# A change to a kernel

A Trainium2 kernel in raw Bass for eight cores. Each change is traced through the code before it is run; then its result is given, and at the end why.

## The inputs

From the reference program:

~~~python
kernel_name = 'mk_seq_preln_d1_jaxref_r4_9e2440'
~~~

The reference program's inputs, by name, type and shape, before any split over the cores:

~~~text
L0_attn_x: float32 [2, 1024, 512]
L0_attn_wq: float32 [512, 512]
L0_attn_wk: float32 [512, 128]
L0_attn_wv: float32 [512, 128]
L0_attn_wo: float32 [512, 512]
L0_ffn_gate_W_packed: int32 [4096, 256]
L0_ffn_gate_scales: float32 [4096, 16]
L0_ffn_up_W_packed: int32 [4096, 256]
L0_ffn_up_scales: float32 [4096, 16]
L0_ffn_down_W_packed: int32 [512, 2048]
L0_ffn_down_scales: float32 [512, 128]
~~~

## The kernel

This version passes the check below. Parts that the changes do not touch are left out, as marked.

~~~python
from contextlib import ExitStack
import concourse.bass as bass
import numpy as np
from concourse import mybir
F32 = mybir.dt.float32
F32R = mybir.dt.float32r
BF16 = mybir.dt.bfloat16
FP8 = mybir.dt.float8e5
I32 = mybir.dt.int32
U32 = mybir.dt.uint32
U8 = mybir.dt.uint8
ALU = mybir.AluOpType
ACT = mybir.ActivationFunctionType
AX_X = mybir.AxisListType.X
P = 128
CORES = 8
B, T, D = 2, 1024, 512
HEADS, KV_HEADS, HD = 16, 4, 32
REP = HEADS // KV_HEADS
KV = KV_HEADS * HD
MLP, QBLOCK = 4096, 32
DC = D // P
BANK = 512
EPS = 1e-5
MASKED = -1e30
GELU_C, GELU_A = 0.7978845608028654, 0.044715
SHARE = CORES // B
OWN = T // SHARE
OWN_TILES = OWN // P
# ... lines 30 to 44 stand in the diff
        def sem(name):
            return ctx.enter_context(nc.semaphore(name))
        def sems(prefix, names):
            return (sem(prefix + n) for n in names.split())
        def in_scope(scope):
            return lambda name, cols, dt=F32: scope.enter_context(nc.sbuf_tensor(name, [P, cols], dt))
        sb = in_scope(ctx)
        x_own = sb("x_own", OWN_TILES * D)
# ... lines 53 to 59 stand in the diff
        neg_mean = sb("neg_mean", TILES)
        var_eps = sb("var_eps", TILES)
        rstd = sb("rstd", TILES)
        minus_half = sb("minus_half", 1)
        neg_part = [sb(f"neg_part{r}", REP * OWN_TILES) for r in range(4)]
        neg_max = [sb(f"neg_max{r}", REP) for r in range(4)]
        max_parts = [sb(f"max_parts{r}", REP * 2, F32R) for r in range(4)]
        xn = [sb(f"xn{r}", D) for r in range(2)]
        lhs_hi = [sb(f"lhs_hi{r}", D, F32R) for r in range(2)]
        lhs_lo = [sb(f"lhs_lo{r}", D, F32R) for r in range(2)]
        attn = [sb(f"attn{r}", D) for r in range(OWN_TILES)]
# ... lines 71 to 73 left out
        signs = sb("signs", 3 * PADDED, U32)
        high_bits = sb("high_bits", 3 * PADDED, U32)
        values = [sb(f"values{r}", 2 * WORDS // 4, U32) for r in range(VALUES)]
        gu_s = [sb(f"gu_s{r}", D) for r in range(2)]
        dn_s = sb("dn_s", D)
        w32 = [sb(f"w32_{r}", 2 * D) for r in range(W_RING)]
# ... lines 80 to 86 stand in the diff
            q_stack = [q_stacks[u // 2][:, u % 2 * REP * P:(u % 2 + 1) * REP * P]
                       for u in range(OWN_TILES * KV_HEADS)]
            with ExitStack() as scope_a:
                sb = in_scope(scope_a)
                x_keys = sb("x_keys", KEY_TILES * D)
# ... lines 92 to 94 left out
                rope = sb("rope", TILES * ROPE_W)
# ... lines 96 to 99 left out
            with ExitStack() as scope_b:
                sb = in_scope(scope_b)
                wo_hi, wo_lo = sb("wo_hi", DC * D, F32R), sb("wo_lo", DC * D, F32R)
                with ExitStack() as scope_wo:
                    wo_raw = in_scope(scope_wo)("wo_raw", DC * D)
# ... lines 105 to 113 stand in the diff
        dn_hi = [sb(f"dn_hi{r}", 2 * D, F32R) for r in range(2)]
        dn_lo = [sb(f"dn_lo{r}", 2 * D, F32R) for r in range(2)]
        y_buf = [sb(f"y_buf{r}", 2 * OWN) for r in range(2)]
        act_hi = [sb(f"act_hi{r}", 2 * OWN, F32R) for r in range(2)]
        act_lo = [sb(f"act_lo{r}", 2 * OWN, F32R) for r in range(2)]
        psum = ctx.enter_context(nc.psum_tensor("psum", [P, 8 * BANK], F32))
        def bank(n, cols=BANK, at=0):
            return psum[:, n * BANK + at:n * BANK + at + cols]
        own_dma, rope_dma, mask_dma, wo_dma = sems("", "own_dma rope_dma mask_dma wo_dma")
        w_dma = [sem("w_kv_dma"), sem("w_q_dma")]
        keys_dma = [sem(f"keys_dma{n}") for n in range(KEY_TILES)]
        codes_dma = [sem(f"codes_dma{r}") for r in range(2)]
        gu_s_dma = [sem(f"gu_s_dma{r}") for r in range(2)]
# ... lines 127 to 143 stand in the diff
        d_gate, d_up, d_square, d_inner, d_tanh, d_gelu, d_y, d_y_hi, d_y_lo, d_down, d_sum, d_out = sems(
            "d_", "gate up square inner tanh gelu y y_hi y_lo down sum out")
        def wait(eng, semaphore, value):
            if value > 0:
                eng.wait_ge(semaphore, value)
        def f32(ap):
            return ap.bitcast(F32)
        def heads_of(ap, n):
            return ap.rearrange("p (h d) -> p h d", h=n)
# ... lines 153 to 159 left out
        def rows_of(own, n):
            return (x_own if own else x_keys)[:, n * D:(n + 1) * D]
        def rope_of(own, n):
            return (n if own else OWN_TILES + n) * ROPE_W
        def w_piece(buf, own):
            return buf[:, 0:DC * D] if own else buf[:, DC * D:DC * (D + 2 * KV)]
        def w_chunk(buf, own, c):
# ... lines 167 to 173 stand in the diff
        UNITS = OWN_TILES * KV_HEADS
        A_XN, A_XT, A_HI, A_LO, A_PROJ, A_ROPE, A_ROT, A_V = 0, 1, 1, 1, 2, 3, 3, 3
# ... lines 176 to 186 left out
        for u in range(UNITS):
            qt = unit(u)[0]
            parts, used = [], 0
            for kb in range(KEY_TILES // OWN_TILES * (qt + 1)):
                skip = max(0, STEP * (kb - KEY_TILES // OWN_TILES * qt))
                cols = REP * (P - skip)
                if used + cols > BANK:
                    chunks.append((u, tuple(parts)))
                    parts, used = [], 0
                parts.append((kb, skip, used))
                used += cols
            chunks.append((u, tuple(parts)))
        CHUNKS = len(chunks)
        FIRST = [min(j for j, (v, _) in enumerate(chunks) if v == u) for u in range(UNITS)]
        LAST = [max(j for j, (v, _) in enumerate(chunks) if v == u) for u in range(UNITS)]
        def chunk_cols(j):
# ... lines 203 to 209 stand in the diff
            piece_slot.insert(0, int(np.floor(at)))
            at -= 1 / RATES[unit(u)[0]]
        LEAD_B = -piece_slot[0]
        maxima_at = {FIRST[u] - LEAD_MAXIMA: u for u in range(UNITS)}
        C_AT, C_PROJ, C_X, C_XN, C_XT, C_LAST = 1, 3, 4, 5, 6, 7
        c_base = [LAST[(t + 1) * KV_HEADS - 1] + LAG_SCALED for t in range(OWN_TILES)]
        C_PARTS = [(0, 0, KV_HEADS, c_base[0]), (1, 0, 2, FIRST[UNITS - 1] - 1), (1, 2, 3, LAST[UNITS - 2] + LAG_SCALED),
                   (1, 3, 4, c_base[1])]
        def c_parts(j, lag):
            return [n for n, (_, _, _, at) in enumerate(C_PARTS) if at + lag == j]
# ... lines 220 to 234 left out
        items = []
        for j in SLOTS_B:
            items += [(j, "piece", n, (b_part_max, n + 1)) for n in pieces_at(j)]
            if j in maxima_at:
                items.append((j, "maxima", maxima_at[j], (b_mt_sb, maxima_at[j] + 1)))
            if j - LAG_OUT_PS in LAST:
# ... lines 241 to 247 stand in the diff
        free_banks = [(0, (a_xt_lo, TILES)), (1, (a_xt_lo, TILES)), (2, (a_rope, TILES - 1))]
        place_of, joined = {}, False
        for j, kind, n, free in items:
            if not joined and j + START_B >= SLOTS_A.stop:
                free_banks.insert(0, (7, (a_kt_sb, KEY_TILES)))
                joined = True
            place_of[kind, n] = free_banks.pop(0)
            if (kind, n) != ("c_proj", OWN_TILES - 1):
                free_banks.append((place_of[kind, n][0], free))
        def item_bank(kind, n):
# ... lines 258 to 271 stand in the diff
        def value_columns(q, m):
            return values[q % VALUES][:, m * 2 * P:(m + 1) * 2 * P].bitcast(FP8)
        def scale_columns(src, m):
            return src[:, m * 2 * P:(m + 1) * 2 * P].unsqueeze(1).broadcast_to([P, 4, 2 * P])
# ... lines 276 to 279 left out
        def weight_slot(q, m):
            return w32[weight_order(q, m) % W_RING]
# ... lines 282 to 287 left out
        GATE, UP, UNPACKED, GU_SCALES, DN_SCALES = (0, 1), 2, 3, 4, 5
        block = ctx.enter_context(nc.Block())
        @block.sync
        def _(sp):
            def load_keys(n):
                sp.dma_start(x_keys[:, n * D:(n + 1) * D], x_keys_in[n * P:(n + 1) * P, :]).then_inc(keys_dma[n], 16)
# ... lines 294 to 301 left out
            sp.dma_start(mask_q[:], mask_q_in.bitcast(BF16)).then_inc(mask_dma, 16)
            sp.dma_start(mask_k[:], mask_k_in.bitcast(BF16)).then_inc(mask_dma, 16)
            for n in range(BEFORE_OWN, KEY_TILES):
                load_keys(n)
            sp.dma_start(dn_s[:], dn_scales_in).then_inc(dn_s_dma, 16)
# ... lines 307 to 316 stand in the diff
                    sp.wait_ge(a_k_parts, KEY_TILES)
                    sp.wait_ge(a_rope, TILES)
                    sp.dma_start(wo_raw[:].rearrange("p (c n) -> p c n", c=DC),
                                 wo_in.rearrange("(c p) n -> p c n", p=P)).then_inc(wo_dma, 16)
            for t in range(OWN_TILES):
                sp.wait_ge(d_out, t + 1)
                sp.dma_start(out[t * P:(t + 1) * P, :], rows_of(True, t)).then_inc(out_dma, 16)
            sp.wait_ge(out_dma, 16 * OWN_TILES)
        @block.gpsimd
        def _(pool):
            pool.memset(minus_half[:], -0.5).then_inc(pool_consts, 1)
            pool.memset(ident[:], 0.0).then_inc(pool_consts, 1)
            pool.memset(ident_bf[:], 0.0).then_inc(pool_consts, 1)
            for r in range(2):
                pool.memset(f32(k_parts[r][:].rearrange("p (g c) -> p g c", g=KV_HEADS)[:, :, 0:HD]), 0.0
# ... lines 332 to 340 stand in the diff
                            ).then_inc(pool_consts, 1)
            for m in (ident[:], ident_bf[:]):
                pool.affine_select(out=m, in_=m, compare_op=ALU.not_equal, fill=1.0, base=0,
# ... lines 344 to 351 stand in the diff
                                   ALU.add).then_inc(veps_sem, 1)
                pool.wait_ge(veps_sem, n + 1)
                pool.tensor_tensor(rstd[:, n:n + 1], var_eps[:, n:n + 1], minus_half[:],
                                   ALU.pow).then_inc(rstd_sem, 1)
            def phase_a(j):
                if j < TILES:
                    pool.wait_ge(a_mean, j + 1)
                    pool.tensor_scalar(neg_mean[:, j:j + 1], mean_var[:, 2 * j:2 * j + 1], -1.0, None,
                                       ALU.mult).then_inc(a_neg_mean, 1)
# ... lines 361 to 369 left out
                if own is not None:
                    r, heads = i % 2, HEADS if own else KV_HEADS
                    dst = q_nat[n] if own else k_nat[n % 2]
# ... lines 373 to 390 left out
            def maximum_parts(n):
                u, _, c = pieces[n]
                maximum = maxima_of(u)[:, :, 0]
                if c > 0:
                    maximum = neg_max[u % 4][:]
                    pool.wait_ge(b_max, u - KV_HEADS + 1)
                else:
                    pool.wait_ge(b_part_max, n + 1)
                wait(pool, b_mt_ps, u - 3)
# ... lines 400 to 402 left out
                pool.tensor_tensor(both[:, :, 1], maximum, f32(both[:, :, 0]), ALU.subtract).then_inc(b_max_parts, 1)
            def phase_b(j):
                if 0 <= (c := j - WO_AT - 1) < DC:
# ... lines 406 to 416 stand in the diff
                if (t := c_tile(j, C_X)) is not None:
                    inverse_deviation(t, c_mean, c_veps, c_rstd)
# ... lines 419 to 425 left out
            pool.wait_ge(c_xt_lo, OWN_TILES)
            for i in range(GROUPS):
# ... lines 428 to 434 left out
                pool.tensor_tensor(act_lo[i % 2][:], y_buf[i % 2][:], f32(act_hi[i % 2][:]),
                                   ALU.subtract).then_inc(d_y_lo, 1)
        @block.scalar
        def _(act):
# ... lines 439 to 441 left out
            def w_high(own, c):
                act.wait_ge(w_dma[own], 16 if own else 32)
                act.activation(w_chunk(w_hi, own, c), w_chunk(w_raw, own, c), ACT.Copy).then_inc(w_hi_done[own], 1)
            def phase_a(j):
                i = j - A_V
                own, n = tile_at(i)
                if own is False:
# ... lines 449 to 455 stand in the diff
                    act.activation(k_stack[:].rearrange("p (g t) -> p g t", g=KV_HEADS)[:, :, n * P:(n + 1) * P],
                                   bank(6 + n % 2).rearrange("p (g t) -> p g t", g=KV_HEADS),
                                   ACT.Copy).then_inc(a_kt_sb, 1)
                own, n = tile_at(j - A_K_HI)
                if own is False:
                    act.wait_ge(a_rotated, j - A_K_HI + 1)
                    wait(act, a_kt_ps, n - 1)
                    slots = k_parts[n % 2][:].rearrange("p (g s d) -> p g s d", g=KV_HEADS, s=4)
                    act.activation(slots[:, :, 1:3, :], heads_of(k_nat[n % 2][:], KV_HEADS).unsqueeze(2)
                                   .broadcast_to([P, KV_HEADS, 2, HD]), ACT.Copy).then_inc(a_k_hi, 1)
# ... lines 466 to 495 left out
            def scales(q):
                act.wait_ge(gu_s_dma[q % 2], 16 * (q // 2 + 1))
                wait(act, w_full, weight_order(q - 1, 1) + 1)
                act.activation(bank(GU_SCALES), gu_s[q % 2][:], ACT.Copy, scale=CODE_SCALE).then_inc(s_scale, 1)
            def weight_high(q, m):
                act.wait_ge(w_full, weight_order(q, m) + 1)
                wait_part_free(act, q, m)
                act.activation(high_part(q, m), weight_slot(q, m)[:], ACT.Copy).then_inc(w_hi_part, 1)
            def phase_b(j):
                if 0 <= (c := j - WO_AT) < DC:
                    act.wait_ge(wo_dma, 16)
                    act.activation(wo_chunk(wo_hi, c), wo_chunk(wo_raw, c), ACT.Copy).then_inc(wo_hi_done, 1)
                if j - 1 in maxima_at:
                    u = maxima_at[j - 1]
# ... lines 510 to 542 stand in the diff
                if j in SLOTS_A:
                    phase_a(j)
# ... lines 545 to 550 stand in the diff
                if i > 0:
                    weight_high(i, 2)
# ... lines 553 to 555 left out
                wait(act, d_y_lo, i - 1)
# ... lines 557 to 560 left out
                act.activation(y[:], y[:], ACT.Tanh, scale=GELU_C * GELU_A).then_inc(d_tanh, 1)
# ... lines 562 to 569 left out
        def _(dve):
# ... lines 571 to 575 left out
            def phase_a(j):
# ... lines 577 to 585 left out
                if own is not None:
                    r, heads = i % 2, HEADS if own else KV_HEADS
                    if i == 0:
                        dve.wait_ge(rope_dma, 16)
# ... lines 590 to 598 stand in the diff
                        last = dve.scalar_tensor_tensor(
                            heads_of(dst[:, 0:heads * HD], heads), heads_of(bank(2 + r, heads * HD), heads),
                            rstd[:, i:i + 1], rope[:, at:at + HD].unsqueeze(1).broadcast_to([P, heads, HD]),
                            ALU.mult, ALU.mult)
                    last.then_inc(a_rope, 1)
                i = j - A_LO
                if 0 <= i < TILES:
                    r = i % 2
                    dve.wait_ge(a_xt_hi, i + 1)
                    dve.tensor_tensor(lhs_lo[r][:], bank(r), f32(lhs_hi[r][:]), ALU.subtract).then_inc(a_xt_lo, 1)
# ... lines 609 to 616 left out
            def row_maximum(n):
                u, h, c = pieces[n]
                if h == 0 and c == 0:
                    wait(dve, b_max_parts, u - 3)
                dve.wait_ge(b_by_query, n + 1)
                dve.tensor_reduce(maxima_of(u)[:, h:h + 1, c], bank(item_bank("piece", n)).unsqueeze(1), axis=AX_X,
                                  op=ALU.max, negate=True).then_inc(b_part_max, 1)
            def unpacking(q):
                src = packed[q % 2][:].rearrange("p (m c) -> p m c", m=3)
# ... lines 626 to 640 stand in the diff
            def unpack_low(q):
                _, low, _, b3, s3, _ = unpacking(q)
                if q >= VALUES:
                    dve.wait_ge(w_full, weight_order(q - VALUES, 2) + 1)
# ... lines 645 to 661 left out
            def full_weights(q, m):
                k = weight_order(q, m)
                dve.wait_ge(s_values, q + 1)
# ... lines 665 to 682 stand in the diff
                for n in pieces_at(j - 1):
                    row_maximum(n)
                for n in pieces_at(j - 1):
                    u, _, c = pieces[n]
# ... lines 687 to 722 stand in the diff
                    dst, hi = (b[:].rearrange("p (c t) -> p c t", c=DC)[:, :, t * P:(t + 1) * P]
                               for b in (xt_lo, xt_hi))
                    dve.tensor_tensor(dst, bank(item_bank("c_xt", t)).rearrange("p (c t) -> p c t", c=DC), f32(hi),
                                      ALU.subtract).then_inc(c_xt_lo, 1)
# ... lines 727 to 735 left out
            for i in range(GROUPS):
# ... lines 737 to 746 left out
                dve.scalar_tensor_tensor(y[:], y[:], 1.0 / GELU_A, gate, ALU.add, ALU.mult).then_inc(d_inner, 1)
# ... lines 748 to 752 left out
                dve.scalar_tensor_tensor(y[:], y[:], 1.0, gate, ALU.add, ALU.mult).then_inc(d_gelu, 1)
                if i + 3 < GROUPS:
                    unpack_high(i + 3)
                dve.wait_ge(d_gelu, i + 1)
                dve.wait_ge(d_up, i + 1)
# ... lines 758 to 770 stand in the diff
                    if lhs_low_done and k == 2 * len(chunks):
                        pe.wait_ge(*lhs_low_done)
                    mm = pe.matmul(dst, lhs(a, c), rhs(b, c), start=k == 0 and c == 0,
                                   stop=k == len(passes) - 1 and c == DC - 1)
                return mm
            def phase_a(j):
                own, n = tile_at(j - A_KT)
                if own is False:
                    pe.wait_ge(a_k_parts, n + 1)
                    wait(pe, a_kt_sb, n - 1)
                    for g in range(KV_HEADS):
                        mm = pe.matmul(bank(6 + n % 2, P, g * P), k_parts[n % 2][:, g * P:(g + 1) * P], ident_r[:],
# ... lines 783 to 785 left out
                if 0 <= i < TILES:
# ... lines 787 to 789 left out
                    for c in range(DC):
                        tr = pe.transpose(bank(r, P, c * P), xn[r][:, c * P:(c + 1) * P], ident[:])
# ... lines 792 to 794 left out
                if own is not None:
                    r, cols = i % 2, D if own else 2 * KV
# ... lines 797 to 811 left out
            def scores_by_query(n):
                u, h, c = pieces[n]
                qt, g = unit(u)
                dst = bank(item_bank("piece", n))
# ... lines 816 to 819 left out
                mm = pe.matmul(dst, q_stack[u][:, h * P:(h + 1) * P],
                               k_stack[:, g * T + c * BANK:g * T + (c + 1) * BANK], start=True, stop=not diagonal)
                if diagonal:
                    mm = pe.matmul(dst, ident_bf[:], mask_q[:], start=False, stop=True)
                mm.then_inc(b_by_query, 1)
            def scores_by_key(j):
                u, parts = chunks[j]
                qt, g = unit(u)
                if j == FIRST[u]:
                    pe.wait_ge(b_mt_sb, u + 1)
                wait(pe, b_exp, j - 1)
                for kb, skip, before in parts:
                    n = REP * (P - skip)
                    dst = bank(3 + j % 2, n, before)
                    diagonal = kb >= KEY_TILES // OWN_TILES * qt
                    mm = pe.matmul(dst.rearrange("p (h q) -> p h q", h=REP),
# ... lines 836 to 838 left out
                    if diagonal:
                        mm = pe.matmul(dst.rearrange("p (h q) -> p h q", h=REP)[:, :, 0:STEP], ident_bf[:],
                                       mask_k[:].rearrange("p (h q) -> p h q", h=REP), start=False, stop=True)
                mm.then_inc(b_by_key, 1)
# ... lines 843 to 860 stand in the diff
                    pe.wait_ge(mask_dma, 32)
                if j == 0:
                    pe.wait_ge(a_rope, TILES)
                    for half in b_qt_sb:
                        pe.wait_ge(half, PAIRS)
                    pe.wait_ge(a_kt_sb, KEY_TILES)
# ... lines 867 to 870 left out
                if j in maxima_at:
# ... lines 872 to 874 left out
                    for h in range(REP):
                        mm = pe.matmul(bank(item_bank("maxima", u), P, h * P)[0:2, :],
                                       max_parts[u % 4][:, 2 * h:2 * h + 2], ident_r[:], start=True, stop=True)
                    mm.then_inc(b_mt_ps, 1)
                if 0 <= j - LAG_PV < CHUNKS:
                    values_product(j - LAG_PV)
                if j - LAG_OUT_PS in LAST:
# ... lines 882 to 891 stand in the diff
                    wait_item_bank(pe, "c_at", n)
                    for c in groups:
                        tr = pe.transpose(bank(item_bank("c_at", n), P, c * P), attn[t][:, c * P:(c + 1) * P],
                                          ident[:])
                    tr.then_inc(c_at_ps, 1)
                for n in c_parts(j, C_PROJ):
                    t, groups, _, _ = c_groups(n)
                    pe.wait_ge(wo_lo_done, DC)
                    pe.wait_ge(c_at_hi, n + 1)
                    if groups[0] == 0:
                        wait_item_bank(pe, "c_proj", t)
                    mm = split_product(bank(item_bank("c_proj", t)),
# ... lines 904 to 906 left out
                    if groups[-1] == KV_HEADS - 1:
                        mm.then_inc(c_proj, 1)
                        if t == OWN_TILES - 1:
                            keep_warm(WARM_NORM)
                if (t := c_tile(j, C_XT)) is not None:
                    pe.wait_ge(c_xn, t + 1)
                    wait_item_bank(pe, "c_xt", t)
                    for c in range(DC):
                        tr = pe.transpose(bank(item_bank("c_xt", t), P, c * P), xn[t][:, c::DC], ident[:])
# ... lines 916 to 922 stand in the diff
                if j >= FIRST_B:
                    phase_b(j - START_B)
            pe.wait_ge(c_xt_lo, OWN_TILES)
            def gate_up(i):
                for m, done in ((0, d_gate), (1, d_up)):
                    pe.wait_ge(w_lo_part, weight_order(i, m) + 1)
                    if m == 0:
                        wait(pe, d_gelu, i - 1)
                    else:
                        wait(pe, d_y, i)
                    for e in range(2):
                        mm = split_product(
# ... lines 935 to 940 left out
            def down(i):
                pe.wait_ge(w_lo_part, weight_order(i, 2) + 1)
                pe.wait_ge(d_y_lo, i + 1)
                for t in range(OWN_TILES):
                    for e in range(2):
                        for k, (a, b) in enumerate(((0, 0), (0, 1), (1, 0))):
                            mm = pe.matmul(
# ... lines 948 to 972 left out
    codes, scales = [], []
# ... lines 974 to 987 left out
    for core in range(CORES):
# ... lines 989 to 991 left out
        mask_q = np.where(np.arange(BANK)[None, :] > own[:, None], np.float32(MASKED), np.float32(0))
# ... lines 993 to 995 left out
            "mask_q": bfloat16_bits(mask_q), "mask_k": bfloat16_bits(np.tile(mask_k, (1, REP)))})
# ... lines 997 to 1007 left out
    for core in range(CORES):
        result[core // SHARE, core % SHARE::SHARE] = r.results[core]["out"]
    return result
~~~

## The check

Each version is built for the chip and then run in the instruction-level simulator with its race detector on. The run must end, and the outputs must be finite and agree with the reference within bounds. A version can fail by a data race, a semaphore race, a deadlock, NaN or inf, wrong values, a read of memory that it has not written, or a refusal by the build. The simulator fills memory that was never written with NaN and refuses most reads of bytes that still belong to an earlier tile. The race detector takes semaphore waits and drains, with what follows from them, as order. Queue order serves between TensorE's matmuls and transposes, except in the row-tile case below; on another engine it does not order a compute instruction's write after an earlier compute instruction's read, whatever the distance. It also counts as data races, when nothing orders them, two engines on one PSUM bank and 32-partition quadrant, reads included; two matmuls from different row tiles of one tiling mode into one bank and quadrant; and two Pool instructions in which different Q7 cores both read or both write the same 16 partitions, the cores being counted from each operand's start partition. A wait on an engine's compute instruction covers its earlier compute instructions. Most reads of SBUF or PSUM bytes last written under another tensor's name are refused, padding included.

## Change 1, to the kernel above

~~~diff
--- before.py
+++ after.py
@@ -30,15 +30,14 @@
 KEY_TILES = T // P
 TILES = OWN_TILES + KEY_TILES
 STEP = P // SHARE
-VW = 2 * HD + 2
-JOINED = HD + 2
+VW, HALF_P = HD + 2, P // 2
 ROPE_W = 2 * HD
 GROUPS = QBLOCK // 2
 WORDS = 3 * D
 QUARTER = P // (D // QBLOCK)
 CODE_SCALE = float(2 ** 14)
 PADDED = P + 2
-W_RING, W_EARLY, W_AHEAD, VALUES, SBUF_SCALED = 3, 2, 2, 3, 1
+W_RING, W_EARLY, W_AHEAD, VALUES = 3, 2, 2, 3
 def block_kernel(nc, x_own_in, x_keys_in, wq_in, wk_in, wv_in, wo_in, rope_in, mask_q_in, mask_k_in, codes_in,
                  gu_scales_in, dn_scales_in, out):
     with ExitStack() as ctx:
@@ -53,7 +52,6 @@
         ident = sb("ident", P)
         ident_r = sb("ident_r", P, F32R)
         ident_bf = sb("ident_bf", P, BF16)
-        join = sb("join", JOINED)
         mask_q, mask_k = sb("mask_q", BANK, BF16), sb("mask_k", REP * STEP, BF16)
         stats = sb("stats", 2 * 6)
         mean_var = sb("mean_var", TILES * 2)
@@ -80,7 +78,7 @@
         with ExitStack() as scope_ab:
             sb = in_scope(scope_ab)
             q_nat = [sb(f"q_nat{r}", D) for r in range(OWN_TILES)]
-            v_parts = sb("v_parts", KV_HEADS * KEY_TILES * VW, F32R)
+            v_parts = sb("v_parts", KV_HEADS * KEY_TILES * HALF_P)
             k_stack = sb("k_stack", KV_HEADS * T, F32R)
             q_parts = [sb(f"q_parts{r}", 2 * REP * 4 * HD, F32R) for r in range(2)]
             q_stacks = [sb(f"q_stacks{n}", 2 * REP * P, F32R) for n in range(OWN_TILES * KV_HEADS // 2)]
@@ -105,9 +103,7 @@
                 gu_hi = [sb(f"gu_hi{r}", 4 * D, F32R) for r in range(2)]
                 gu_lo = [sb(f"gu_lo{r}", 4 * D, F32R) for r in range(2)]
                 probs = [sb(f"probs{r}", BANK) for r in range(4)]
-                probs_hi = [sb(f"probs_hi{r}", BANK, F32R) for r in range(4)]
-                probs_lo = [sb(f"probs_lo{r}", BANK, F32R) for r in range(4)]
-                out_t = [sb(f"out_t{r}", BANK) for r in range(2)]
+                out_t = [sb(f"out_t{r}", 2 * P) for r in range(2)]
                 inv_sum = sb("inv_sum", REP)
                 xt_hi, xt_lo = sb("xt_hi", DC * OWN, F32R), sb("xt_lo", DC * OWN, F32R)
         sb = in_scope(ctx)
@@ -127,17 +123,17 @@
         dn_s_dma, out_dma = sems("", "dn_s_dma out_dma")
         w_hi_done, w_lo_done = ([sem(f"w_{part}_{n}_done") for n in ("kv", "q")] for part in ("hi", "lo"))
         pool_consts, wo_hi_done, wo_lo_done = sems("", "pool_consts wo_hi_done wo_lo_done")
-        a_stats, a_mean, a_neg_mean, a_veps, a_rstd, a_xn, a_xt_ps, a_xt_hi, a_xt_lo, a_proj, a_v_hi, a_rope, \
+        a_stats, a_mean, a_neg_mean, a_veps, a_rstd, a_xn, a_xt_ps, a_xt_hi, a_xt_lo, a_proj, a_v, a_rope, \
             a_rotated, a_k_hi, a_k_parts, a_kt_ps, a_kt_sb = sems(
-                "a_", "stats mean neg_mean veps rstd xn xt_ps xt_hi xt_lo proj v_hi rope "
+                "a_", "stats mean neg_mean veps rstd xn xt_ps xt_hi xt_lo proj v rope "
                       "rotated k_hi k_parts kt_ps kt_sb")
         b_q_hi, b_q_parts, b_qt_ps, b_by_query, b_part_max, b_max, b_max_hi, b_max_parts, b_mt_ps, b_mt_sb, \
-            b_by_key, b_exp, b_hi, b_lo, b_pv, b_out_sb, b_out_ps, b_inv, b_scaled = sems(
-                "b_", "q_hi q_parts qt_ps by_query part_max max max_hi max_parts mt_ps mt_sb by_key exp hi lo pv "
-                      "out_sb out_ps inv scaled")
+            b_by_key, b_exp, b_pv, b_out_sb, b_out_ps, b_inv, b_scaled = sems(
+                "b_", "q_hi q_parts qt_ps by_query part_max max max_hi max_parts mt_ps mt_sb by_key exp pv out_sb "
+                      "out_ps inv scaled")
         b_qt_sb = [sem(f"b_qt_sb{r}") for r in range(2)]
-        c_at_ps, c_at_hi, c_at_lo, c_proj, c_x, c_stats, c_mean, c_veps, c_rstd, c_xn, c_xt_ps, c_xt_hi, c_xt_lo = sems(
-            "c_", "at_ps at_hi at_lo proj x stats mean veps rstd xn xt_ps xt_hi xt_lo")
+        c_at_ps, c_at_hi, c_at_lo, c_proj, c_x, c_kept, c_stats, c_mean, c_veps, c_rstd, c_xn, c_xt_ps, c_xt_hi, c_xt_lo = sems(
+            "c_", "at_ps at_hi at_lo proj x kept stats mean veps rstd xn xt_ps xt_hi xt_lo")
         s_packed, s_low_bits, s_low, s_high_bits, s_values, s_scale, s_dn_scale = sems(
             "s_", "packed low_bits low high_bits values scale dn_scale")
         w_full, w_hi_part, w_lo_part = sems("w_", "full hi_part lo_part")
@@ -167,7 +163,7 @@
             cols = D if own else 2 * KV
             return w_piece(buf, own)[:, c * cols:(c + 1) * cols]
         def v_part(t, at, cols):
-            return v_parts[:].rearrange("p (g t c) -> p g t c", g=KV_HEADS, c=VW)[:, :, t, at:at + cols]
+            return v_parts[:].rearrange("p (g t c) -> p g t c", g=KV_HEADS, c=HALF_P)[:, :, t, at:at + cols]
         def queries_of(pair):
             qt, g = unit(2 * pair)
             return heads_of(q_nat[qt][:, g * P:(g + 2) * P], 2 * REP)
@@ -203,7 +199,7 @@
             kb, skip, before = chunks[j][1][-1]
             return before + REP * (P - skip)
         pieces = [(u, h, c) for u in range(UNITS) for h in range(REP) for c in range(unit(u)[0] + 1)]
-        LEAD_MAXIMA, LAG_PV, LAG_OUT_SB, LAG_OUT_PS, LAG_SCALED = 2, 3, 4, 5, 6
+        LEAD_MAXIMA, LAG_PV, LAG_OUT_SB, LAG_OUT_PS, LAG_SCALED = 2, 2, 3, 4, 5
         RATES = (3, 1.143)
         piece_slot, at = [], FIRST[-1] - LEAD_MAXIMA - 2 + 1e-6
         for u, _, _ in reversed(pieces):
@@ -241,7 +237,7 @@
                 u = LAST.index(j - LAG_OUT_PS)
                 items.append((j, "out", u, (b_scaled, u + 1)))
             items += [(j, "c_at", n, (c_at_lo, n + 1)) for n in c_parts(j, C_AT)]
-            items += [(j, "c_proj", C_PARTS[n][0], (c_x, C_PARTS[n][0] + 1)) for n in c_parts(j, C_PROJ)
+            items += [(j, "c_proj", C_PARTS[n][0], (c_kept, C_PARTS[n][0] + 1)) for n in c_parts(j, C_PROJ)
                       if C_PARTS[n][1] == 0]
             if (t := c_tile(j, C_XT)) is not None:
                 items.append((j, "c_xt", t, (c_xt_lo, t + 1)))
@@ -258,14 +254,12 @@
             return place_of[kind, n][0]
         def wait_item_bank(eng, kind, n):
             eng.wait_ge(*place_of[kind, n][1])
-        PACK_AT = {-4: 0, -3: 1, c_base[-1] + C_AT: 2, c_base[-1] + C_PROJ: 3}
-        UNPACK_AT = {6: 0, CHUNKS + 1: 1, c_base[-1] + C_LAST: 2}
-        SCALES_AT = CHUNKS + 1
-        W_FULL_AT = {16: (0, 0), 22: (0, 1), CHUNKS + 2: (1, 0), c_base[-1] + C_AT + 1: (1, 1),
-                     c_base[-1] + C_XN: (0, 2)}
+        PACK_AT = {-4: 0, -3: 1, 20: 2, c_base[-1] + C_PROJ: 3}
+        UNPACK_AT = {5: 0, 14: 1, 25: 2}
+        W_FULL_AT = {12: (0, 0), 17: (0, 1), 22: (1, 0), 27: (1, 1), 32: (0, 2)}
         W_HI_PART_AT = {s + 1: v for s, v in W_FULL_AT.items()}
         W_LO_PART_AT = {s + 2: v for s, v in W_FULL_AT.items()}
-        WARM_START, WARM_NORM, WARM_SPLIT = 8, 30, 12
+        WARM_START, WARM_NORM, WARM_SPLIT = 8, 14, 6
         WO_AT = 6
         def wo_chunk(buf, c):
             return buf[:, c * D:(c + 1) * D]
@@ -307,10 +301,10 @@
             for q in range(GROUPS):
                 wait(sp, s_packed, q - 1)
                 sp.dma_start(codes[q % 2][:], codes_in[q]).then_inc(codes_dma[q % 2], 16)
-                if 0 <= q - 2 < SBUF_SCALED:
+                if 0 <= q - 2 < W_EARLY:
                     sp.wait_ge(w_full, weight_order(q - 2, 1) + 1)
                 else:
-                    wait(sp, s_scale, q - 2 - SBUF_SCALED + 1)
+                    wait(sp, s_scale, q - 2 - W_EARLY + 1)
                 sp.dma_start(gu_s[q % 2][:], gu_scales_in[q]).then_inc(gu_s_dma[q % 2], 16)
                 if q == 1:
                     sp.wait_ge(a_kt_sb, KEY_TILES)
@@ -332,9 +326,9 @@
                             ).then_inc(pool_consts, 1)
                 pool.memset(f32(q_parts[r][:].rearrange("p (h c) -> p h c", h=2 * REP)[:, :, 0:HD]), 0.0
                             ).then_inc(pool_consts, 1)
-            ones = v_parts[:].rearrange("p (b c) -> p b c", c=VW)
-            pool.memset(f32(ones[:, :, 2 * HD:2 * HD + 1]), 1.0).then_inc(pool_consts, 1)
-            pool.memset(f32(ones[:, :, 2 * HD + 1:VW]), 0.0).then_inc(pool_consts, 1)
+            ones = v_parts[:].rearrange("p (b c) -> p b c", c=HALF_P)
+            pool.memset(ones[:, :, HD:HD + 1], 1.0).then_inc(pool_consts, 1)
+            pool.memset(ones[:, :, HD + 1:HALF_P], 0.0).then_inc(pool_consts, 1)
             pool.wait_ge(pool_consts, 9)
             for r in range(2):
                 pool.memset(f32(k_parts[r][:].rearrange("p (g c) -> p g c", g=KV_HEADS)[:, :, 0:2]), 1.0
@@ -344,8 +338,6 @@
                                    pattern=[[-1, P]], channel_multiplier=1).then_inc(pool_consts, 1)
             pool.wait_ge(pool_consts, 13)
             pool.tensor_copy(ident_r[:], ident[:]).then_inc(pool_consts, 1)
-            pool.tensor_tensor(join[:, 0:HD], ident[:, 0:HD], ident[:, HD:2 * HD], ALU.add).then_inc(pool_consts, 1)
-            pool.tensor_copy(join[:, HD:JOINED], ident[:, 2 * HD:VW]).then_inc(pool_consts, 1)
             def inverse_deviation(n, mean_sem, veps_sem, rstd_sem):
                 pool.wait_ge(mean_sem, n + 1)
                 pool.tensor_scalar(var_eps[:, n:n + 1], mean_var[:, 2 * n + 1:2 * n + 2], EPS, None,
@@ -406,11 +398,6 @@
                     pool.wait_ge(wo_hi_done, c + 1)
                     pool.tensor_tensor(wo_chunk(wo_lo, c), wo_chunk(wo_raw, c), f32(wo_chunk(wo_hi, c)),
                                        ALU.subtract).then_inc(wo_lo_done, 1)
-                if 0 <= j - 2 < CHUNKS:
-                    n, r = chunk_cols(j - 2), (j - 2) % 4
-                    pool.wait_ge(b_hi, j - 1)
-                    pool.tensor_tensor(probs_lo[r][:, 0:n], probs[r][:, 0:n], f32(probs_hi[r][:, 0:n]),
-                                       ALU.subtract).then_inc(b_lo, 1)
                 for n in pieces_at(j - 1):
                     if last_piece(n):
                         maximum_parts(n)
@@ -449,7 +436,7 @@
                     act.wait_ge(a_rstd, i + 1)
                     act.wait_ge(a_proj, i + 1)
                     act.activation(v_part(n, 0, HD), heads_of(bank(2 + i % 2, KV, KV), KV_HEADS),
-                                   ACT.Copy, scale=rstd[:, i:i + 1]).then_inc(a_v_hi, 1)
+                                   ACT.Copy, scale=rstd[:, i:i + 1]).then_inc(a_v, 1)
                 own, n = tile_at(j - A_KT_SB)
                 if own is False:
                     act.wait_ge(a_kt_ps, n + 1)
@@ -510,33 +497,30 @@
                     act.wait_ge(b_mt_ps, u + 1)
                     act.activation(q_stack[u][0:2, :], bank(item_bank("maxima", u))[0:2, :],
                                    ACT.Copy).then_inc(b_mt_sb, 1)
-                if 0 <= j - 1 < CHUNKS:
-                    n, r = chunk_cols(j - 1), (j - 1) % 4
-                    act.wait_ge(b_exp, j)
-                    wait(act, b_pv, j - 4)
-                    act.activation(probs_hi[r][:, 0:n], probs[r][:, 0:n], ACT.Copy).then_inc(b_hi, 1)
                 if 0 <= j < CHUNKS:
                     n = chunk_cols(j)
                     act.wait_ge(b_by_key, j + 1)
-                    wait(act, b_lo, j - 3)
+                    wait(act, b_pv, j - 3)
                     act.activation(probs[j % 4][:, 0:n], bank(3 + j % 2, n), ACT.Exp).then_inc(b_exp, 1)
+                if j - LAG_OUT_SB in LAST:
+                    u = LAST.index(j - LAG_OUT_SB)
+                    act.wait_ge(b_pv, LAST[u] + 1)
+                    wait(act, b_out_ps, u - 1)
+                    act.activation(out_t[u % 2][:], bank(5 + u % 2, 2 * P), ACT.Copy).then_inc(b_out_sb, 1)
                 for n in c_parts(j, C_AT):
                     t, _, at, cols = c_groups(n)
                     act.wait_ge(c_at_ps, n + 1)
                     act.activation(lhs_hi[t][:, at:at + cols], bank(item_bank("c_at", n), cols, at),
                                    ACT.Copy).then_inc(c_at_hi, 1)
                 if (t := c_tile(j, C_XT)) is not None:
+                    act.wait_ge(c_xn, t + 1)
+                    act.activation(rows_of(True, t), bank(item_bank("c_proj", t)), ACT.Copy).then_inc(c_kept, 1)
                     act.wait_ge(c_xt_ps, t + 1)
                     act.activation(xt_hi[:].rearrange("p (c t) -> p c t", c=DC)[:, :, t * P:(t + 1) * P],
                                    bank(item_bank("c_xt", t)).rearrange("p (c t) -> p c t", c=DC),
                                    ACT.Copy).then_inc(c_xt_hi, 1)
                 if j in PACK_AT:
                     pack(PACK_AT[j])
-                if j == SCALES_AT:
-                    scales(1)
-                    act.wait_ge(dn_s_dma, 16)
-                    act.wait_ge(b_out_sb, UNITS - 1)
-                    act.activation(bank(DN_SCALES), dn_s[:], ACT.Copy, scale=CODE_SCALE).then_inc(s_dn_scale, 1)
                 if j in W_HI_PART_AT:
                     weight_high(*W_HI_PART_AT[j])
             for j in SLOTS:
@@ -545,6 +529,8 @@
                 if j >= FIRST_B:
                     phase_b(j - START_B)
             act.wait_ge(c_xt_lo, OWN_TILES)
+            act.wait_ge(dn_s_dma, 16)
+            act.activation(bank(DN_SCALES), dn_s[:], ACT.Copy, scale=CODE_SCALE).then_inc(s_dn_scale, 1)
             scales(W_AHEAD)
             for i in range(GROUPS):
                 y = y_buf[i % 2]
@@ -590,9 +576,7 @@
                     dve.wait_ge(a_rstd, i + 1)
                     dve.wait_ge(a_proj, i + 1)
                     if not own:
-                        dve.wait_ge(a_v_hi, n + 1)
-                        dve.scalar_tensor_tensor(v_part(n, HD, HD), heads_of(bank(2 + r, KV, KV), KV_HEADS),
-                                                 rstd[:, i:i + 1], f32(v_part(n, 0, HD)), ALU.mult, ALU.subtract)
+                        dve.wait_ge(a_v, n + 1)
                     wait(dve, a_rotated, i - 1)
                     for which, dst in enumerate((by_cos[r], by_sin[r])):
                         at = rope_of(own, n) + which * HD
@@ -626,15 +610,13 @@
                 low, high = (values[q % VALUES][:].rearrange("p (m n c) -> p m n c", m=3, n=2)[:, :, n]
                              for n in range(2))
                 b3, s3, h3 = (t[:].rearrange("p (m c) -> p m c", m=3)[:, :, 0:P] for t in (bits, signs, high_bits))
-                if q >= SBUF_SCALED:
+                if q > W_EARLY:
                     s3 = h3 = bank(UNPACKED, WORDS // 4).bitcast(U32).rearrange("p (m c) -> p m c", m=3)
                 return src, low, high, b3, s3, h3
             def unpack_low_bits(q):
                 src, _, _, b3, s3, _ = unpacking(q)
                 dve.wait_ge(s_packed, q + 1)
                 wait(dve, s_values, q)
-                if q == SBUF_SCALED:
-                    dve.wait_ge(b_exp, CHUNKS)
                 dve.tensor_scalar(s3, src, 4, 0x80808080, ALU.logical_shift_left, ALU.bitwise_and)
                 dve.tensor_scalar(b3, src, 1, 0x0E0E0E0E, ALU.logical_shift_left,
                                   ALU.bitwise_and).then_inc(s_low_bits, 1)
@@ -665,18 +647,24 @@
                 wait(dve, w_lo_part, k - W_RING + 1)
                 values4 = value_columns(q, m).rearrange("p (n c) -> p n c", n=4)
                 dst = weight_slot(q, m)[:].rearrange("p (n c) -> p n c", n=4)
-                if m == 2:
+                if (q, m) == (0, 2):
+                    dve.wait_ge(dn_s_dma, 16)
+                    dve.scalar_tensor_tensor(
+                        weight_slot(q, m)[:].rearrange("p (n c) -> p n c", n=2),
+                        value_columns(q, m).rearrange("p (n c) -> p n c", n=2), CODE_SCALE,
+                        dn_s[:].unsqueeze(1).broadcast_to([P, 2, D]), ALU.mult, ALU.mult).then_inc(w_full, 1)
+                elif m == 2:
                     dve.wait_ge(s_dn_scale, 1)
                     dve.tensor_tensor(
                         weight_slot(q, m)[:].rearrange("p (n c) -> p n c", n=2),
                         value_columns(q, m).rearrange("p (n c) -> p n c", n=2),
                         bank(DN_SCALES).unsqueeze(1).broadcast_to([P, 2, D]), ALU.mult).then_inc(w_full, 1)
-                elif q < SBUF_SCALED:
+                elif q < W_EARLY:
                     dve.wait_ge(gu_s_dma[q % 2], 16)
                     dve.scalar_tensor_tensor(dst, values4, CODE_SCALE, scale_columns(gu_s[q % 2], m), ALU.mult,
                                              ALU.mult).then_inc(w_full, 1)
                 else:
-                    dve.wait_ge(s_scale, q - SBUF_SCALED + 1)
+                    dve.wait_ge(s_scale, q - W_EARLY + 1)
                     dve.tensor_tensor(dst, values4, scale_columns(bank(GU_SCALES), m),
                                       ALU.mult).then_inc(w_full, 1)
             def phase_b(j):
@@ -687,36 +675,32 @@
                     if last_piece(n) and c > 0:
                         dve.wait_ge(b_part_max, n + 1)
                         dve.tensor_reduce(neg_max[u % 4][:], maxima_of(u), axis=AX_X, op=ALU.min).then_inc(b_max, 1)
-                if j - LAG_OUT_SB in LAST:
-                    u = LAST.index(j - LAG_OUT_SB)
-                    dve.wait_ge(b_pv, LAST[u] + 1)
-                    wait(dve, b_out_ps, u - 1)
-                    dve.tensor_copy(out_t[u % 2][0:VW, :], bank(5 + u % 2)[0:VW, :]).then_inc(b_out_sb, 1)
                 if j - LAG_SCALED in LAST:
                     u = LAST.index(j - LAG_SCALED)
                     qt, g = unit(u)
-                    sums = bank(item_bank("out", u), REP * JOINED).rearrange("p (h c) -> p h c", h=REP)
-                    inv = inv_sum[:].unsqueeze(2).broadcast_to([P, REP, HD])
-                    dst = heads_of(attn[qt][:, g * P:(g + 1) * P], REP)
+                    sums = bank(item_bank("out", u), 2 * P).rearrange("p (b a c) -> p a b c", b=2, a=2)
+                    inv = inv_sum[:].rearrange("p (a b) -> p a b", a=2)
+                    dst = attn[qt][:, g * P:(g + 1) * P].rearrange("p (a b d) -> p a b d", a=2, b=2)
                     dve.wait_ge(b_out_ps, u + 1)
                     wait(dve, b_scaled, u)
-                    dve.reciprocal(inv_sum[:], sums[:, :, HD]).then_inc(b_inv, 1)
+                    dve.reciprocal(inv, sums[:, :, :, HD]).then_inc(b_inv, 1)
                     dve.wait_ge(b_inv, u + 1)
-                    dve.tensor_tensor(dst, sums[:, :, 0:HD], inv, ALU.mult).then_inc(b_scaled, 1)
+                    dve.tensor_tensor(dst, sums[:, :, :, 0:HD], inv.unsqueeze(3).broadcast_to([P, 2, 2, HD]),
+                                      ALU.mult).then_inc(b_scaled, 1)
                 for n in c_parts(j, C_AT):
                     t, _, at, cols = c_groups(n)
                     dve.wait_ge(c_at_hi, n + 1)
                     dve.tensor_tensor(lhs_lo[t][:, at:at + cols], bank(item_bank("c_at", n), cols, at),
                                       f32(lhs_hi[t][:, at:at + cols]), ALU.subtract).then_inc(c_at_lo, 1)
                 if (t := c_tile(j, C_X)) is not None:
-                    x = rows_of(True, t)
+                    x = bank(item_bank("c_proj", t))
                     dve.wait_ge(c_proj, t + 1)
-                    dve.tensor_tensor(x, x, bank(item_bank("c_proj", t)), ALU.add).then_inc(c_x, 1)
+                    dve.tensor_tensor(x, rows_of(True, t), x, ALU.add).then_inc(c_x, 1)
                     dve.wait_ge(c_x, t + 1)
                     moments(x, t, c_stats, c_mean)
                 if (t := c_tile(j, C_XN)) is not None:
                     dve.wait_ge(c_rstd, t + 1)
-                    dve.tensor_scalar(xn[t][:], rows_of(True, t), mean_var[:, 2 * t:2 * t + 1], rstd[:, t:t + 1],
+                    dve.tensor_scalar(xn[t][:], bank(item_bank("c_proj", t)), mean_var[:, 2 * t:2 * t + 1], rstd[:, t:t + 1],
                                       ALU.subtract, ALU.mult).then_inc(c_xn, 1)
                 if (t := c_tile(j, C_LAST)) is not None:
                     dve.wait_ge(c_xt_hi, t + 1)
@@ -758,13 +742,14 @@
                 dve.scalar_tensor_tensor(y[:], y[:], 0.5, up, ALU.mult, ALU.mult).then_inc(d_y, 1)
             for t in range(OWN_TILES):
                 dve.wait_ge(d_sum, t + 1)
+                dve.wait_ge(c_kept, t + 1)
                 dve.tensor_tensor(rows_of(True, t), rows_of(True, t), bank(6 + t), ALU.add).then_inc(d_out, 1)
         @block.tensor
         def _(pe):
-            pe.wait_ge(pool_consts, 16)
+            pe.wait_ge(pool_consts, 14)
             def keep_warm(n):
                 for _ in range(n):
-                    pe.matmul(bank(6, P), ident_r[:], ident_r[:], start=True, stop=True)
+                    pe.matmul(bank(6), ident_bf[:], mask_q[:], start=True, stop=True)
             def split_product(dst, lhs, rhs, lhs_low_done=None, chunks=range(DC)):
                 passes = [(0, b, c) for c in chunks for b in range(2)] + [(1, 0, c) for c in chunks]
                 for k, (a, b, c) in enumerate(passes):
@@ -843,18 +828,18 @@
             def values_product(j):
                 u, parts = chunks[j]
                 g = unit(u)[1]
-                acc = bank(5 + u % 2)[0:VW, :].rearrange("p (h q) -> p h q", h=REP)
+                acc = bank(5 + u % 2, 2 * P).rearrange("p (h q) -> p h q", h=2)
                 if j == FIRST[u]:
                     wait(pe, b_out_sb, u - 1)
-                pe.wait_ge(b_lo, j + 1)
+                pe.wait_ge(b_exp, j + 1)
                 for kb, skip, before in parts:
                     n = REP * (P - skip)
-                    at = (g * KEY_TILES + kb) * VW
-                    for k, part in enumerate((probs_hi, probs_lo)):
-                        mm = pe.matmul(acc[:, :, skip:], v_parts[:, at:at + VW],
-                                       part[j % 4][:, before:before + n].rearrange("p (h q) -> p h q", h=REP),
-                                       start=kb == 0 and k == 0,
-                                       stop=j == LAST[u] and (kb, skip, before) == parts[-1] and k == 1)
+                    at = (g * KEY_TILES + kb) * HALF_P
+                    heads = probs[j % 4][:, before:before + n].rearrange("p (h q) -> p h q", h=REP)
+                    for half in range(2):
+                        mm = pe.matmul(acc[half * HALF_P:(half + 1) * HALF_P, :, skip:], v_parts[:, at:at + HALF_P],
+                                       heads[:, 2 * half:2 * half + 2, :], start=kb == 0,
+                                       stop=j == LAST[u] and (kb, skip, before) == parts[-1])
                 mm.then_inc(b_pv, 1)
             def phase_b(j):
                 if j == -LEAD_B:
@@ -882,10 +867,10 @@
                     u = LAST.index(j - LAG_OUT_PS)
                     pe.wait_ge(b_out_sb, u + 1)
                     wait_item_bank(pe, "out", u)
-                    for h in range(REP):
-                        mm = pe.matmul(bank(item_bank("out", u), JOINED, h * JOINED),
-                                       out_t[u % 2][0:VW, h * P:(h + 1) * P], join[0:VW, :], start=True, stop=True)
-                    mm.then_inc(b_out_ps, 1)
+                    for b in range(2):
+                        tr = pe.transpose(bank(item_bank("out", u), P, b * P), out_t[u % 2][:, b * P:(b + 1) * P],
+                                          ident[:])
+                    tr.then_inc(b_out_ps, 1)
                 for n in c_parts(j, C_AT):
                     t, groups, _, _ = c_groups(n)
                     pe.wait_ge(b_scaled, t * KV_HEADS + groups[-1] + 1)
@@ -916,7 +901,6 @@
                     tr.then_inc(c_xt_ps, 1)
                     if t == OWN_TILES - 1:
                         keep_warm(WARM_SPLIT)
-            keep_warm(WARM_START)
             for j in SLOTS:
                 if j in SLOTS_A:
                     phase_a(j)
~~~

### Trace

1. Hunks in order.
 - Constants: `VW, HALF_P = 34, 64`; `JOINED` and `SBUF_SCALED` go.
 - `join`, `probs_hi` and `probs_lo` go. `v_parts` becomes F32 with 4*8*64 = 2048 columns; `out_t` gets 256 columns.
 - Semaphores: `a_v_hi` becomes `a_v`; `b_hi` and `b_lo` go; `c_kept` is new.
 - Lags become PV 2, OUT_SB 3, OUT_PS 4, SCALED 5. The `c_proj` bank is freed by `c_kept`.
 - The pack, unpack and weight slots move; `SCALES_AT` goes; warm counts change.
 - SP: `gu_s` waits. Pool: `ones` memsets, join block and low-probability block removed.
 - ACT: copies to `out_t` and `rows_of`, late DN scale write.
 - DVE: v residual removed, `(0, 2)` scaled from SBUF, head layout changed, x kept in PSUM.
 - PE: `pool_consts` 14, `keep_warm` on `mask_q`, values by halves, two transposes, no start warm-up.

2. Constants on Pool: 3 memsets, then 2*2 = 4, then `ones` 2 gives 9, which meets `wait_ge(pool_consts, 9)`. Two k memsets and two `affine_select` give 13, and the `ident_r` copy gives 14. PE's 14 is right. `v_parts` columns 0:32 come from `a_v`, 32 from the 1.0 memset, 33:64 from the zero memset, so each block is fully written. PE waits `a_rope, TILES`, and DVE waits `a_v, n + 1` before that rope, so all eight v tiles are ordered.

3. Chunks: a qt=0 unit has columns 512 | 384 | 256+128, so 3 chunks; a qt=1 unit has five of 512, one of 384 and one of 384, so 7. CHUNKS = 40. FIRST = 0,3,6,9,12,19,26,33 and LAST = 2,5,8,11,18,25,32,39. `c_base` = 16, 44.

4. Values product: do two halves in one bank clear each other? Half 0 writes partitions 0–63, half 1 writes 64–127. The Trainium skill's PSUM page makes the zero region bank × written quadrants, so each `start=kb == 0` clears only its own quadrants. kb=0 has skip 0 and covers all 256 columns. Both use K=128, so there is one row tile. Operands are F32 on both sides. Closed.

5. Head layout: head 2a+b sits at partitions 64a..64a+63, columns 128b... After transposing b, columns are 128b+64a+c, matching `"p (b a c) -> p a b c"`; `dst` is (a b d), again head 2a+b. The sum is at c=32. Correct.

6. Probability ring: exp(j) waits `b_pv, j - 3`, the count of chunk j-4, the previous user of `probs[j % 4]`. `out_t[u % 2]` waits `b_out_ps, u - 1`, and bank 5+u%2 waits `b_out_sb, u - 1`. Closed.

7. x in PSUM: `c_x` has one PSUM input, as required on VectorE. ACT's write to `rows_of` waits `c_xn, t + 1`, after DVE's reads, and the final sum waits `c_kept`. Does the later release deadlock? Pieces fall at one per slot from 1 to 29, with doubles at 8, 15, 22 among the qt=1 pieces. With four rotating banks, `c_proj` 0 (slot 19) is followed by p20, p21, p22a, p22b, so p22b waits `c_kept` 1. ACT gives that in slot 22 after exp(22). It resolves if PE issues `scores_by_key(22)` before the pieces; those calls lie in left-out lines, so the point stays open.

8. `keep_warm` writes bank 6 after `c_proj` of tile 1, after PE's wait on `b_out_sb` 8; `mask_q` is covered by `mask_dma, 32`. DN_SCALES, bank 5, is written after `c_xt_lo`, which follows all attention reads. Closed.

9. Scales: `scales(2)` is now the first increment, and `q - W_EARLY + 1` is 1 for q=2. SP at q=4 waits `s_scale` 1. The `(0, 2)` product has operands [P,2,512] and waits `dn_s_dma`. Unpacking q=2 uses SBUF scratch; q=3 uses bank 3 after the slots. Consistent.

10. The moved weight slots: `(0, 2)` goes from `c_base[-1] + C_XN` to slot 32, so its high part is at 33 and its low part at 34. Where do these parts live? `dn_hi` and `dn_lo` are allocated under `ctx` after `scope_ab` closes, so with scoped allocation they reuse its bytes from the start. `scope_ab` holds `q_nat` 2*2 KiB = [0, 4 KiB), then `v_parts` 2048*4 = 8 KiB = [4, 12 KiB). The new tensors are `dn_hi0` [0, 4), `dn_hi1` [4, 8), `dn_lo0` [8, 12) KiB.

11. `dn_hi0` covers only `q_nat`, whose queries are consumed before `b_qt_sb`'s final wait. `dn_lo0` covers `v_parts` columns 1024–2047, exactly g=2 and g=3. Are these dead at slot 34? No. Unit 6 (g=2) has chunks 26–32, read by PE in slots 28–34; unit 7 (g=3) has chunks 33–39, read in slots 35–41. Formerly the low part came at slot `c_base[-1] + 7`, after all of these.

12. Does a wait order the write? Its chain runs through ACT's high part at slot 33. ACT there has passed exp(33), which waited `b_pv` 30, covering values chunks 0–29. Chunk 30 (kb=4) reads columns (2*8+4)*64 = 1280–1343, and chunks 31 and 32 follow; none is covered. ACT's wait for `b_pv` 33 comes in slot 35 and DVE's `b_out_ps` 7 in slot 37. `high_part`, the low-part body and `wait_part_free` are left out, but a wait on ACT or DVE for unit 7's product ahead of slot 34's work would hold back ACT or DVE work which later slots need. The low write therefore likely meets reads of `v_parts` with no order, and unit 7 would then read weights as values.

13. Ranking: the bank-rotation doubt of step 7 is undecided. The overlap of step 10 follows from the allocation order and slots. Its first form is the low-part write against chunk 30–32 reads by PE, an unordered SBUF access; reads under another tensor's name and wrong attention values come after. The forecast is a data race on the bytes shared by `dn_lo0` and `v_parts`.

Verdict before the run: it fails with a data race (chance of passing: 10 in 100).

### Result

The version failed with a data race.

~~~text
RaceCondition: Single-core race (core 0)
WRITE(dn_lo0) without proper synchronization with prior op READ(v_parts) which is PE instruction #523, but this WRITE is only synchronized with PE instructions through #515.
Prior Instruction I-2872 :  PE Matmult out=[dt.float32@psum_set+265216:[[4096, 64], [1, 256]]] in=[dt.float32@probs1_set+256:[[512, 128], [1, 256]], dt.float32@v_parts_set+1536:[[2048, 128], [1, 64]]] start_tensor_calc=True stop_tensor_calc=False tile_size=(128, 64) tile_position=(0, 64)  update:S[b_pv]++1
Current Instruction I-334 :  PL TensorTensor wait:S[w_hi_part]>=5 out=[dt.float32r@dn_lo0_set:[[1024, 128], [1, 1024]]] in=[dt.float32@w32_1_set:[[1024, 128], [1, 1024]], dt.float32@dn_hi0_set:[[1024, 128], [1, 1024]]] op=AluOpType.subtract  update:S[w_lo_part]++1
~~~

## Trying a fix

Steps 10 to 12 found this. `dn_lo0` at `w_hi_part` 5 is `(0, 2)`; offset 1536 is (3*8+0)*64 in `v_parts`, read with `probs1`, so the reported read is chunk 33 (unit 7), not chunks 30–32. The low part must be ordered after chunk 39; ACT's wait for `b_pv` 40 supplies that.

~~~diff
--- before.py
+++ after.py
@@ -257,5 +257,5 @@
         PACK_AT = {-4: 0, -3: 1, 20: 2, c_base[-1] + C_PROJ: 3}
         UNPACK_AT = {5: 0, 14: 1, 25: 2}
-        W_FULL_AT = {12: (0, 0), 17: (0, 1), 22: (1, 0), 27: (1, 1), 32: (0, 2)}
+        W_FULL_AT = {12: (0, 0), 17: (0, 1), 22: (1, 0), 27: (1, 1), LAST[-1] + LAG_OUT_SB: (0, 2)}
         W_HI_PART_AT = {s + 1: v for s, v in W_FULL_AT.items()}
         W_LO_PART_AT = {s + 2: v for s, v in W_FULL_AT.items()}
~~~

`(0, 2)` is now scaled in slot 42, its high part made in 43 and its low part in 44. ACT passes `b_pv` 40 in slot 42, so `w_hi_part` 5 carries every `v_parts` read to Pool. The order of the weights, the counts and the space stay the same. The main risk is a fault in the later slots or the MLP that this race hid; the printed waits there look complete. Chance of passing: 84 in 100.

The patched version passed the check.

The pass confirms that a low part in slot 44 meets no live `v_parts` read; the patched version was not run on a chip. The patch cures the fault: ACT's wait for `b_pv` 40 in slot 42 stands before its high part in 43. It gives up slot 32 for `(0, 2)`, and the bytes stay shared. By the printed order, full weights in slot 41 would do too, as ACT's slot-42 wait precedes `weight_high` there; that was not run.

## Why change 1 failed

The deciding rule is that tensors allocated from `ctx` after `scope_ab` has closed reuse its bytes, so their first writes need an order after the last reads there. It comes from the allocation order in the code and from the message. Before the change the slot `c_base[-1] + C_XN` protected these lines: it placed the low part after all attention reads. On a chip (not run) the overview page calls unsynchronised access to the same memory a real hazard: an early write would make PE multiply by weights in place of values.

The trace in hindsight. The forecast was right, by the right cause. Step 12 is false where it says that none of chunks 30–32 is covered. In slot 33 ACT also waits `c_at_ps` 2 before `weight_high`, and PE issues those transposes after `values_product(31)`, so chunks 30 and 31 are ordered before the write. The numbers fit: two score matmuls and the six value matmuls of chunks 32 and 33 lie between #515 and the end of #523. Chunk 32 and the unit-7 reads stay unordered, so the race stands, but step 13's "chunk 30–32" should be chunk 32. Step 12 rested on the left-out low-part body and `wait_part_free`; the message shows Pool doing the write and says that it is ordered after PE only through #515, which settles that doubt. Step 7's bank doubt is settled too: the patched version leaves those lines alone and passes.

To carry over. When a write is moved to an earlier slot, work out which bytes its buffer takes over from a closed scope, and check that a wait orders it after the last read of the old tensor there.
